# A change to a kernel

A Trainium2 kernel in Tile for eight cores. Each change is traced through the code before it is run; then its result is given, and at the end why.

## The inputs

From the reference program:

~~~python
kernel_name = 'mk_vit_tower_d1_tok_img1024_r4_1e751f'
~~~

The reference program's inputs, by name, type and shape, before any split over the cores:

~~~text
x: bfloat16 [2, 1, 1024, 256]
L0_tok_W1: bfloat16 [256, 128]
L0_tok_b1: bfloat16 [128]
L0_tok_W2: bfloat16 [128, 1]
L0_tok_b2: bfloat16 [1]
L0_attn_W_kv: bfloat16 [256, 64]
L0_attn_g_kv: bfloat16 [64]
L0_attn_W_kdec: bfloat16 [64, 256]
L0_attn_W_vdec: bfloat16 [64, 256]
L0_attn_W_q: bfloat16 [256, 128]
L0_attn_W_qdec: bfloat16 [128, 256]
L0_attn_W_krope: bfloat16 [256, 512]
L0_attn_W_qrope: bfloat16 [128, 512]
L0_attn_W_o: bfloat16 [256, 256]
L0_ffn_gate_weight: bfloat16 [8, 256]
L0_ffn_gate_up_proj: bfloat16 [8, 512, 256]
L0_ffn_down_proj: bfloat16 [8, 256, 256]
L0_ffn_similarity_matrix: bfloat16 [8, 8]
~~~

## The kernel

This version passes the check below.

~~~python
import numpy as np
import concourse.bass as bass
from concourse import mybir
BF = mybir.dt.bfloat16
F32 = mybir.dt.float32
U32 = mybir.dt.uint32
ALU = mybir.AluOpType
ACT = mybir.ActivationFunctionType
ENG = mybir.EngineType
AX = mybir.AxisListType
GROUPS = [list(range(8))]
def input_shard_spec():
    heads = ("core_b", "hbm")
    every = ("core_a", "core_b", "hbm")
    return {
        "x": ("core_a", None, None, None),
        "L0_attn_W_kdec": (None, heads),
        "L0_attn_W_vdec": (None, heads),
        "L0_attn_W_qdec": (None, heads),
        "L0_attn_W_krope": (None, heads),
        "L0_attn_W_qrope": (None, heads),
        "L0_ffn_gate_up_proj": (every, None, None),
        "L0_ffn_down_proj": (every, None, None),
    }
def _rope_table():
    inv = 1.0 / 10000.0 ** (np.arange(0, 32, 2, dtype=np.float32) / 32)
    fr = np.outer(np.arange(1024, dtype=np.float32), inv)
    emb = np.concatenate([fr, fr], -1)
    cos = np.tile(np.cos(emb).T, (4, 1))
    sin = np.tile(np.sin(emb).T, (4, 1))
    return np.stack([cos, sin], 1).astype(np.float32)
def _pair_perms():
    p = np.zeros((128, 2, 2, 128), np.float32)
    for h in range(4):
        for d in range(32):
            dst = 64 * (h % 2) + d
            p[32 * h + d, h // 2, 0, dst] = 1.0
            if d < 16:
                p[32 * h + d + 16, h // 2, 1, dst] = -1.0
            else:
                p[32 * h + d - 16, h // 2, 1, dst] = 1.0
    return p.reshape(128, 512)
def drain(*gens):
    for g in gens:
        for _ in g:
            pass
def chain(*gens):
    for g in gens:
        yield from g
def weave(main, bg, n=1):
    for _ in main:
        for _ in range(n):
            next(bg, None)
def kernel(tc, ins, outs):
    import ml_dtypes
    nc = tc.nc
    out = outs[0]
    x = ins["x"]
    SC = float(48.0 ** -0.5)
    eye = np.eye(128, dtype=np.float32)
    blk = np.kron(np.eye(2), np.ones((64, 64))).astype(np.float32)
    tri = -1.0e30 * np.tril(np.ones((128, 128), np.float32), -1)
    cb = np.concatenate([eye, blk, tri, _pair_perms()], 1).astype(ml_dtypes.bfloat16)
    cb_d = nc.inline_tensor(cb, name="consts_bf")
    cs_d = nc.inline_tensor(_rope_table().astype(ml_dtypes.bfloat16), name="rope_cs")
    cf = np.concatenate([eye, np.tile(np.arange(8, dtype=np.float32), (128, 1))], 1)
    cf_d = nc.inline_tensor(cf.astype(np.float32), name="consts_f32")
    bm = np.zeros((2, 128, 2), np.float32)
    bm[0, :, 0] = 1.0
    bm[1, :, 1] = 1.0
    bm_d = nc.inline_tensor(bm, name="batch_mask")
    with (
        tc.sbuf_pool(name="cst", bufs=1) as cst,
        tc.sbuf_pool(name="per", bufs=1) as per,
        tc.sbuf_pool(name="wrk", bufs=2) as wrk,
        tc.sbuf_pool(name="pp", bufs=4) as pp,
        tc.psum_pool(name="ps_s", bufs=2) as ps_s,
        tc.psum_pool(name="ps_o", bufs=1) as ps_o,
        tc.psum_pool(name="ps_m", bufs=3) as ps_m,
    ):
        def mtile(shape, dt=F32):
            return ps_m.tile(shape, dt, name="m", tag="m")
        def stile():
            return ps_s.tile([128, 2, 512], F32, name="s", tag="s")
        nc.scalar.preload_act_table_set("natural_log_exp_and_others")
        xs = [per.tile([128, 4, 256], BF, name=f"xs{c}") for c in range(2)]
        def load_x(c, lo, n, eng):
            r0 = c * 512 + lo * 128
            eng.dma_start(out=xs[c][:, lo:lo + n, :],
                          in_=x[0, 0, r0:r0 + 128 * n, :].rearrange("(t p) d -> p t d", p=128))
        load_x(0, 0, 2, nc.sync)
        cbt = cst.tile([128, 896], BF, name="cbt")
        nc.scalar.dma_start(out=cbt[:, 0:384], in_=cb_d[:, 0:384])
        load_x(0, 2, 2, nc.sync)
        idb, blkones, trim = cbt[:, 0:128], cbt[:, 128:256], cbt[:, 256:384]
        perm = cbt[:, 384:896].rearrange("p (a b m) -> p a b m", a=2, b=2)
        w_q = cst.tile([128, 2, 128], BF, name="w_q")
        nc.scalar.dma_start(out=w_q[:], in_=ins["L0_attn_W_q"][:, :].rearrange("(k p) f -> p k f", p=128))
        w_kv = cst.tile([128, 2, 64], BF, name="w_kv")
        nc.sync.dma_start(out=w_kv[:], in_=ins["L0_attn_W_kv"][:, :].rearrange("(k p) f -> p k f", p=128))
        w_kr = cst.tile([128, 2, 128], BF, name="w_kr")
        nc.scalar.dma_start(out=w_kr[:], in_=ins["L0_attn_W_krope"][:, :].rearrange("(k p) f -> p k f", p=128))
        w_qr = cst.tile([128, 128], BF, name="w_qr")
        nc.sync.dma_start(out=w_qr[:], in_=ins["L0_attn_W_qrope"][:, :])
        cs = [cst.tile([128, 2, 512], BF, name=f"cs{c}") for c in range(2)]
        nc.scalar.dma_start(out=cs[0][:], in_=cs_d[:, :, 0:512])
        nc.sync.dma_start(out=cbt[:, 384:896], in_=cb_d[:, 384:896])
        w_kd0 = cst.tile([64, 64], BF, name="w_kd0")
        nc.gpsimd.dma_start(out=w_kd0[:], in_=ins["L0_attn_W_kdec"][:, :])
        w_qd0 = cst.tile([128, 64], BF, name="w_qd0")
        nc.gpsimd.dma_start(out=w_qd0[:], in_=ins["L0_attn_W_qdec"][:, :])
        gkv0 = cst.tile([128, 1], BF, name="gkv0")
        for hf in range(2):
            nc.gpsimd.dma_start(out=gkv0[64 * hf:64 * hf + 64, :], in_=ins["L0_attn_g_kv"][:].rearrange("(p o) -> p o", o=1))
        w_vd = cst.tile([64, 64], BF, name="w_vd")
        nc.gpsimd.dma_start(out=w_vd[:], in_=ins["L0_attn_W_vdec"][:, :])
        load_x(1, 0, 4, nc.sync)
        nc.sync.dma_start(out=cs[1][:], in_=cs_d[:, :, 512:1024])
        wgu = per.tile([128, 4, 256], BF, name="wgu")
        nc.sync.dma_start(out=wgu[:], in_=ins["L0_ffn_gate_up_proj"][0].rearrange("(t p) h -> p t h", p=128))
        wdn = per.tile([128, 2, 256], BF, name="wdn")
        nc.sync.dma_start(out=wdn[:], in_=ins["L0_ffn_down_proj"][0].rearrange("(t p) f -> p t f", p=128))
        gw = cst.tile([8, 256], BF, name="gw")
        nc.sync.dma_start(out=gw[:], in_=ins["L0_ffn_gate_weight"][:, :])
        pid = nc.sync.partition_id()
        bmask = cst.tile([128, 2], F32, name="bmask")
        nc.sync.dma_start(out=bmask[:], in_=bm_d[bass.ds(pid // 4, 1), :, :].rearrange("o p b -> (o p) b"))
        w_o = cst.tile([128, 2, 256], BF, name="w_o")
        nc.sync.dma_start(out=w_o[:], in_=ins["L0_attn_W_o"][:, :].rearrange("(k p) f -> p k f", p=128))
        xres = []
        for c in range(2):
            t = per.tile([128, 256], BF, name=f"xres{c}")
            nc.sync.dma_start(out=t[:], in_=x[0, 0, bass.ds((pid % 4) * 128 + c * 512, 128), :])
            xres.append(t)
        cft = cst.tile([128, 136], F32, name="cft")
        nc.sync.dma_start(out=cft[:], in_=cf_d[:, :])
        idf, iota8 = cft[:, 0:128], cft[:, 128:136]
        sim0 = cst.tile([8, 8], BF, name="sim0")
        nc.sync.dma_start(out=sim0[:], in_=ins["L0_ffn_similarity_matrix"][:, :])
        w_kd = cst.tile([64, 2, 2, 64], BF, name="w_kd")
        w_qd = cst.tile([128, 2, 2, 64], BF, name="w_qd")
        V = [per.tile([128, 4, 4, 17], BF, name=f"V{c}") for c in range(2)]
        KH = [per.tile([128, 4, 512], BF, name=f"KH{c}") for c in range(2)]
        zb = cst.tile([128, 512], BF, name="zb")
        nc.vector.memset(zb[:], 0.0)
        nc.vector.memset(w_kd[:], 0.0)
        nc.vector.memset(w_qd[:], 0.0)
        for v in V:
            nc.vector.memset(v[:, :, :, 16:17], 1.0)
        eps5 = cst.tile([128, 1], F32, name="eps5")
        nc.vector.memset(eps5[:], 1e-5)
        eps6 = cst.tile([128, 1], F32, name="eps6")
        nc.vector.memset(eps6[:], 1e-6)
        ones_f = cst.tile([128, 128], F32, name="ones_f")
        nc.vector.memset(ones_f[:], 1.0)
        e_base = cst.tile([128, 8], F32, name="e_base")
        nc.gpsimd.memset(e_base[:], float(np.e))
        mhalf = cst.tile([128, 1], F32, name="mhalf")
        nc.gpsimd.memset(mhalf[:], -0.5)
        nc.gpsimd.tensor_copy(w_kd[:, :, :, 32:48], w_kd0[:].rearrange("p (a b s) -> p a b s", a=2, b=2))
        nc.gpsimd.tensor_copy(w_qd[:, :, :, 32:48], w_qd0[:].rearrange("p (a b s) -> p a b s", a=2, b=2))
        for hh in range(2):
            nc.vector.memset(KH[0][64 - 64 * hh:128 - 64 * hh, hh::2, :], 0.0)
        gkv = cst.tile([128, 1], F32, name="gkv")
        nc.gpsimd.tensor_copy(gkv[:], gkv0[:])
        for hh in range(2):
            nc.gpsimd.memset(KH[1][64 - 64 * hh:128 - 64 * hh, hh::2, :], 0.0)
        wall = per.tile([128, 8, 1536], BF, name="wall")
        gateT = cst.tile([128, 2, 8], F32, name="gateT")
        gsum = cst.tile([128, 8], F32, name="gsum")
        idm = cst.tile([128, 2, 128], BF, name="idm")
        K1 = cst.tile([8, 8], F32, name="K1")
        K2 = cst.tile([8, 8], F32, name="K2")
        mine = per.tile([128, 1536], BF, name="wmine")
        def expert_t(n):
            tp = mtile([128, 512], BF)
            for t in range(4):
                if n < 2:
                    src = wgu[:, t, 128 * n:128 * n + 128]
                else:
                    src = wdn[:, t % 2, 128 * (t // 2):128 * (t // 2) + 128]
                nc.tensor.transpose(tp[:, 128 * t:128 * t + 128], src, idb)
            nc.scalar.copy(mine[:, 512 * n:512 * n + 512], tp[:])
            if n < 2:
                return
            with tc.collective(replica_groups=GROUPS, shared_outs=[wall[:]], sems=1) as cc:
                (sem,) = cc.sems
                inc = cc.remote_dma_broadcast_einops(wall[:], mine[:], remote_sem=sem, repeat="R p f -> S p R f")
                cc.wait_inc(sem, inc, acquire=[wall[:]])
        def experts():
            gt = mtile([128, 2, 8], BF)
            for k in range(2):
                nc.tensor.transpose(gt[:, k, :], gw[:, 128 * k:128 * k + 128], idb[0:8, 0:8])
            nc.vector.tensor_copy(gateT[:], gt[:])
            for b in range(2):
                nc.vector.tensor_scalar(idm[:, b, :], idb, bmask[:, b:b + 1], None, op0=ALU.mult)
            yield
            gp = mtile([128, 8])
            for k in range(2):
                nc.tensor.matmul(gp[:], lhsT=ones_f[:], rhs=gateT[:, k, :], start=(k == 0), stop=(k == 1))
            nc.vector.tensor_scalar(gsum[:], gp[:], -1.0, None, op0=ALU.mult)
            simf = cst.tile([8, 8], F32, name="simf")
            nc.vector.tensor_copy(simf[:], sim0[:])
            nc.vector.scalar_tensor_tensor(K1[:], simf[:], 0.7, simf[:], op0=ALU.is_ge, op1=ALU.mult)
            noti = cst.tile([8, 8], F32, name="noti")
            nc.vector.tensor_scalar(noti[:], idf[0:8, 0:8], -1.0, 1.0, op0=ALU.mult, op1=ALU.add)
            nc.vector.tensor_tensor(K1[:], K1[:], noti[:], op=ALU.mult)
            nc.vector.scalar_tensor_tensor(K1[:], idf[0:8, 0:8], 1.0e30, K1[:], op0=ALU.mult, op1=ALU.add)
            nc.vector.tensor_scalar(K2[:], idf[0:8, 0:8], 0.1, None, op0=ALU.mult)
            yield
        QP = [[per.tile([128, 512], BF, name=f"QP{c}{hp}") for hp in range(2)] for c in range(2)]
        def warm(n, cols=512):
            t = ps_o.tile([128, 512], F32, name="o", tag="o")
            for _ in range(n):
                nc.tensor.matmul(t[:, 0:cols], lhsT=zb[:, 0:128], rhs=zb[:, 0:cols], start=True, stop=True)
        class PhaseA:
            def __init__(self, c):
                self.c = c
                self.pr = {}
                for nm, shp, dt in (("st", [128, 4, 6], F32), ("mv", [128, 4, 2], F32), ("lv", [128, 4], F32),
                                    ("rs", [128, 4], F32), ("xn", [128, 4, 256], BF), ("xnT", [128, 2, 512], BF)):
                    setattr(self, nm, wrk.tile(shp, dt, name=nm))
            def stats(self, hf):
                for t in (2 * hf, 2 * hf + 1):
                    nc.vector.bn_stats(self.st[:, t, :], xs[self.c][:, t, :])
                    nc.vector.bn_aggr(self.mv[:, t, :], self.st[:, t, :])
            def rstd(self, hf, n=2):
                ts = slice(2 * hf, 2 * hf + n)
                nc.scalar.activation(self.lv[:, ts], self.mv[:, ts, 1], ACT.Ln, bias=eps5[:])
                nc.scalar.activation(self.rs[:, ts], self.lv[:, ts], ACT.Exp, scale=-0.5)
            def norm(self, hf, eng):
                for tt in (2 * hf, 2 * hf + 1):
                    eng.tensor_scalar(self.xn[:, tt, :], xs[self.c][:, tt, :], self.mv[:, tt, 0:1],
                                            self.rs[:, tt:tt + 1], op0=ALU.subtract, op1=ALU.mult)
            def trans(self, hf, act):
                tp = mtile([128, 2, 256], BF)
                for t in range(2):
                    for k in range(2):
                        nc.tensor.transpose(tp[:, k, 128 * t:128 * t + 128],
                                            self.xn[:, 2 * hf + t, 128 * k:128 * k + 128], idb)
                dst = self.xnT[:, :, 256 * hf:256 * hf + 256]
                if act:
                    nc.scalar.copy(dst, tp[:])
                else:
                    nc.vector.tensor_copy(dst, tp[:])
            def qc_mm(self):
                self.qcp = mtile([128, 512])
                for k in range(2):
                    nc.tensor.matmul(self.qcp[:], lhsT=w_q[:, k, :], rhs=self.xnT[:, k, :], start=(k == 0), stop=(k == 1))
            def qc_ev(self, act):
                self.qc = wrk.tile([128, 512], BF, name="qc")
                (nc.scalar.copy if act else nc.vector.tensor_copy)(self.qc[:], self.qcp[:])
            def kv_mm(self):
                self.kvp = mtile([128, 256])
                for hf in range(2):
                    for k in range(2):
                        nc.tensor.matmul(self.kvp[64 * hf:64 * hf + 64, :], lhsT=w_kv[:, k, :],
                                         rhs=self.xnT[:, k, 256 * hf:256 * hf + 256], start=(k == 0), stop=(k == 1))
            def kv_sq(self):
                self.sq = wrk.tile([128, 256], BF, name="sq")
                nc.scalar.activation(self.sq[:], self.kvp[:], ACT.Square)
            def ss_mm(self):
                self.ssp = mtile([128, 256])
                nc.tensor.matmul(self.ssp[:], lhsT=blkones, rhs=self.sq[:], start=True, stop=True)
            def kv_rms(self):
                lkv = wrk.tile([128, 256], F32, name="lkv")
                nc.scalar.activation(lkv[:], self.ssp[:], ACT.Ln, scale=1.0 / 64, bias=eps6[:])
                self.rkv = wrk.tile([128, 256], F32, name="rkv")
                nc.scalar.activation(self.rkv[:], lkv[:], ACT.Exp, scale=-0.5)
            def kv_norm(self):
                self.kvn = wrk.tile([64, 512], BF, name="kvn")
                for hf in range(2):
                    hs = slice(64 * hf, 64 * hf + 64)
                    nc.vector.scalar_tensor_tensor(self.kvn[:, 256 * hf:256 * hf + 256], self.kvp[hs, :],
                                                   gkv[hs, 0:1], self.rkv[hs, :], op0=ALU.mult, op1=ALU.mult)
            def rope_mm(self, name, a=None):
                a = mtile([128, 512])[:] if a is None else a
                ops = [(w_qr[:], self.qc[:])] if name == "q" else [(w_kr[:, k, :], self.xnT[:, k, :]) for k in range(2)]
                for i, (w, r) in enumerate(ops):
                    nc.tensor.matmul(a, lhsT=w, rhs=r, start=(i == 0), stop=(i == len(ops) - 1))
                setattr(self, "a" + name, a)
            def rope_t(self, name):
                t = wrk.tile([128, 2, 512], BF, name="t" + name)
                nc.vector.tensor_tensor(t[:], getattr(self, "a" + name).unsqueeze(1).broadcast_to([128, 2, 512]),
                                        cs[self.c][:], op=ALU.mult)
                setattr(self, "t" + name, t)
            def pair_mm(self, name, hp, dst=None):
                wc = (w_qd if name == "q" else w_kd)[:, hp].rearrange("p b s -> p (b s)")
                rc = (self.qc if name == "q" else self.kvn)[:]
                t = getattr(self, "t" + name)
                pr = mtile([128, 512])[:] if dst is None else dst
                for s in range(2):
                    nc.tensor.matmul(pr, lhsT=perm[:, hp, s, :], rhs=t[:, s, :], start=(s == 0), stop=False)
                nc.tensor.matmul(pr, lhsT=wc, rhs=rc, start=False, stop=True)
                self.pr[name, hp] = pr
            def pair_ev(self, name, hp, act):
                pr = self.pr[name, hp]
                ev = nc.scalar.copy if act else nc.vector.tensor_copy
                if name == "q":
                    ev(QP[self.c][hp][:], pr)
                else:
                    for hh in range(2):
                        hs = slice(64 * hh, 64 * hh + 64)
                        ev(KH[self.c][hs, 2 * hp + hh, :], pr[hs, :])
            def pair(self, name, hp, act, dst):
                self.pair_mm(name, hp, dst)
                self.pair_ev(name, hp, act)
            def vals(self, act):
                vp = mtile([128, 4, 64])
                for t in range(4):
                    nc.tensor.matmul(vp[:, t, :], lhsT=self.kvn[:, 128 * t:128 * t + 128], rhs=w_vd[:], start=True, stop=True)
                (nc.scalar.copy if act else nc.vector.tensor_copy)(
                    V[self.c][:, :, :, 0:16], vp[:].rearrange("p t (h s) -> p t h s", h=4))
        def phase_a0(A, B):
            A.stats(0)
            A.rstd(0)
            A.stats(1)
            A.rstd(1)
            A.norm(0, nc.vector)
            A.trans(0, True)
            A.norm(1, nc.vector)
            warm(2)
            A.trans(1, False)
            warm(3)
            sa, sb = stile()[:, 0, :], stile()[:, 0, :]
            A.kv_mm()
            A.rope_mm("k", sa)
            A.qc_mm()
            B.stats(0)
            A.kv_sq()
            A.qc_ev(True)
            A.ss_mm()
            A.rope_mm("q", sb)
            A.kv_rms()
            A.rope_t("k")
            for k in range(2):
                expert_t(k)
            warm(2)
            A.kv_norm()
            A.rope_t("q")
            sa = stile()[:, 0, :]
            A.pair_mm("k", 0)
            A.pair_ev("k", 0, True)
            A.pair_mm("k", 1, sa)
            A.pair_ev("k", 1, True)
            expert_t(2)
            sb = stile()[:, 0, :]
            A.pair_mm("q", 0)
            A.pair_mm("q", 1, sb)
            A.pair_ev("q", 0, False)
            A.pair_ev("q", 1, False)
            A.vals(True)
            B.stats(1)
            B.rstd(0, 4)
        def phase_a1(B):
            B.norm(0, nc.vector)
            B.norm(1, nc.vector)
            yield
            B.trans(0, False)
            B.trans(1, False)
            yield
            B.kv_mm()
            B.qc_mm()
            yield
            B.qc_ev(False)
            B.kv_sq()
            yield
            B.rope_mm("q")
            B.ss_mm()
            yield
            B.rope_t("q")
            yield
            B.kv_rms()
            B.kv_norm()
            yield
            B.pair_mm("q", 0)
            B.pair_mm("q", 1)
            yield
            B.pair_ev("q", 0, True)
            B.pair_ev("q", 1, False)
            yield
            B.rope_mm("k")
            yield
            B.rope_t("k")
            yield
            yield
            for hp in range(2):
                B.pair_mm("k", hp)
                yield
                B.pair_ev("k", hp, False)
            B.vals(False)
            yield
        rcv = [per.tile([128, 8, 64], BF, name=f"rcv{c}") for c in range(2)]
        def attn(c):
            o = ps_o.tile([128, 16, 17], F32, name="o", tag="o")
            nk = 4 * (c + 1)
            units = [(i, hp) for i in range(nk) for hp in range(2)]
            offs = lambda i: 128 * (i % 4) if i // 4 == c else 0
            ss = {}
            def scores(u):
                i, hp = units[u]
                ci, ti, off = i // 4, i % 4, offs(i)
                s = stile()
                for hh in range(2):
                    diag = ci == c
                    if diag:
                        nc.tensor.matmul(s[:, hh, off:off + 128], lhsT=idb, rhs=trim, start=True, stop=False,
                                         skip_group_check=True)
                    nc.tensor.matmul(s[:, hh, off:512], lhsT=KH[ci][:, 2 * hp + hh, 128 * ti:128 * ti + 128],
                                     rhs=QP[c][hp][:, off:512], start=not diag, stop=True, skip_group_check=True)
                ss[u] = s
            scores(0)
            scores(1)
            for u, (i, hp) in enumerate(units):
                ci, ti, off = i // 4, i % 4, offs(i)
                s = ss.pop(u)
                p = pp.tile([128, 2, 512], BF, name="p", tag="p")
                nc.scalar.activation(p[:, :, off:512], s[:, :, off:512], ACT.Exp, scale=SC)
                if u + 2 < len(units):
                    scores(u + 2)
                for qt in range(off // 128, 4):
                    for hh in range(2):
                        h = 2 * hp + hh
                        nc.tensor.matmul(o[:, 4 * qt + h, :], lhsT=p[:, hh, 128 * qt:128 * qt + 128],
                                         rhs=V[ci][:, ti, h, :], start=(u == 0 and qt == 0 and hh == 0),
                                         stop=(i == nk - 1), skip_group_check=True)
                yield
            attn_o[c] = o
        attn_o = {}
        def send_o(c):
            o = attn_o[c]
            rcp = wrk.tile([128, 16], F32, name="rcp")
            nc.vector.reciprocal(rcp[:], o[:, :, 16])
            snd = per.tile([128, 8, 64], BF, name=f"snd{c}")
            for b in range(2):
                nc.vector.tensor_tensor(
                    snd[:, 4 * b:4 * b + 4, :].rearrange("p t (h d) -> p (t h) d", h=4), o[:, :, 0:16],
                    rcp[:].unsqueeze(2).broadcast_to([128, 16, 16]), op=ALU.mult)
            with tc.collective(replica_groups=GROUPS, shared_outs=[rcv[c][:]], sems=1) as cc:
                (sem,) = cc.sems
                inc = cc.remote_dma_broadcast_einops(rcv[c][:], snd[:], remote_sem=sem, rearrange="R p S f -> S p R f")
                cc.wait_inc(sem, inc, acquire=[rcv[c][:]])
        hres = [per.tile([128, 256], F32, name=f"h{g}") for g in range(2)]
        xT = [per.tile([128, 2, 128], BF, name=f"x2T{g}") for g in range(2)]
        oh1 = [per.tile([128, 8], F32, name=f"oh{g}") for g in range(2)]
        aT = [per.tile([8, 128], F32, name=f"aT{g}") for g in range(2)]
        keep = {}
        def post(g):
            tp = mtile([128, 2, 128])
            for k in range(2):
                for b in range(2):
                    nc.tensor.matmul(tp[:, k, :], lhsT=rcv[g][:, 4 * b + 2 * k:4 * b + 2 * k + 2, :].rearrange("p r f -> p (r f)"),
                                     rhs=idm[:, b, :], start=(b == 0), stop=(b == 1))
            attT = wrk.tile([128, 2, 128], BF, name="attT")
            nc.vector.tensor_copy(attT[:], tp[:])
            yield
            op = mtile([128, 256])
            nc.tensor.matmul(op[:], lhsT=idb, rhs=xres[g][:], start=True, stop=False)
            for k in range(2):
                nc.tensor.matmul(op[:], lhsT=attT[:, k, :], rhs=w_o[:, k, :], start=False, stop=(k == 1))
            hp_ = mtile([128, 2, 128])
            for m in range(2):
                ms = slice(128 * m, 128 * m + 128)
                nc.tensor.matmul(hp_[:, m, :], lhsT=xres[g][:, ms], rhs=idb, start=True, stop=False)
                for k in range(2):
                    nc.tensor.matmul(hp_[:, m, :], lhsT=w_o[:, k, ms], rhs=attT[:, k, :], start=False, stop=(k == 1))
            st = wrk.tile([128, 6], F32, name="st2")
            mv = wrk.tile([128, 2], F32, name="mv2")
            nc.vector.bn_stats(st[:], op[:])
            nc.vector.bn_aggr(mv[:], st[:])
            ve = wrk.tile([128, 1], F32, name="ve")
            nc.vector.tensor_scalar(ve[:], mv[:, 1:2], 1e-5, None, op0=ALU.add)
            rs = wrk.tile([128, 1], F32, name="rs2")
            nc.gpsimd.tensor_tensor(rs[:], ve[:], mhalf[:], op=ALU.pow)
            hT = wrk.tile([128, 2, 128], F32, name="hT")
            nc.vector.tensor_copy(hT[:], hp_[:])
            yield
            yield
            lp = mtile([128, 8])
            for k in range(2):
                nc.tensor.matmul(lp[:], lhsT=hT[:, k, :], rhs=gateT[:, k, :], start=(k == 0), stop=(k == 1))
            xn = wrk.tile([128, 256], BF, name="xn2")
            nc.vector.tensor_scalar(xn[:], op[:], mv[:, 0:1], rs[:], op0=ALU.subtract, op1=ALU.mult)
            yield
            nc.scalar.copy(hres[g][:], op[:])
            xp = mtile([128, 2, 128], BF)
            for k in range(2):
                nc.tensor.transpose(xp[:, k, :], xn[:, 128 * k:128 * k + 128], idb)
            nc.vector.tensor_copy(xT[g][:], xp[:])
            yield
            lg = wrk.tile([128, 8], F32, name="lg")
            nc.vector.scalar_tensor_tensor(lg[:], gsum[:], mv[:, 0:1], lp[:], op0=ALU.mult, op1=ALU.add)
            m8 = wrk.tile([128, 8], F32, name="m8")
            i8 = wrk.tile([128, 8], U32, name="i8")
            nc.vector.max(m8[:], lg[:])
            nc.vector.max_index(i8[:], m8[:], lg[:])
            idx = wrk.tile([128, 2], F32, name="idx")
            nc.vector.tensor_copy(idx[:], i8[:, 0:2])
            nc.vector.tensor_scalar(oh1[g][:], iota8, idx[:, 0:1], None, op0=ALU.is_equal)
            keep[g] = (m8, idx, rs)
            yield
        def weights(g):
            m8, idx, rs = keep[g]
            dm = wrk.tile([128, 8], F32, name="dm")
            nc.vector.tensor_scalar(dm[:], m8[:], m8[:, 0:1], rs[:, 0:1], op0=ALU.subtract, op1=ALU.mult)
            ex = wrk.tile([128, 8], F32, name="ex")
            if g == 0:
                yield
                nc.scalar.activation(ex[:], dm[:], ACT.Exp)
            else:
                nc.gpsimd.tensor_tensor(ex[:], e_base[:], dm[:], op=ALU.pow)
            yield
            sm = wrk.tile([128, 1], F32, name="sm")
            nc.vector.reduce_sum(sm[:], ex[:], axis=AX.X)
            s2 = wrk.tile([128, 1], F32, name="s2")
            nc.vector.tensor_tensor(s2[:], ex[:, 0:1], ex[:, 1:2], op=ALU.add)
            dn = wrk.tile([128, 1], F32, name="dn")
            nc.vector.scalar_tensor_tensor(dn[:], sm[:], 1e-12, s2[:], op0=ALU.mult, op1=ALU.max)
            rd = wrk.tile([128, 1], F32, name="rd")
            nc.vector.reciprocal(rd[:], dn[:])
            w2 = wrk.tile([128, 2], F32, name="w2")
            nc.vector.tensor_scalar(w2[:], ex[:, 0:2], rd[:, 0:1], None, op0=ALU.mult)
            a2 = wrk.tile([128, 8], F32, name="a2")
            nc.vector.tensor_scalar(a2[:], iota8, idx[:, 1:2], w2[:, 1:2], op0=ALU.is_equal, op1=ALU.mult)
            a = wrk.tile([128, 8], F32, name="a")
            nc.vector.scalar_tensor_tensor(a[:], oh1[g][:], w2[:, 0:1], a2[:], op0=ALU.mult, op1=ALU.add)
            ap_ = mtile([8, 128])
            nc.tensor.transpose(ap_[:], a[:], idf)
            nc.vector.tensor_copy(aT[g][:], ap_[:])
            yield
        call = per.tile([8, 8, 8], F32, name="call")
        R = per.tile([8, 8], F32, name="Rmap")
        def counts():
            cp = mtile([8, 8])
            for g in range(2):
                nc.tensor.matmul(cp[:], lhsT=ones_f[:, 0:8], rhs=oh1[g][:], start=(g == 0), stop=(g == 1))
            cnt = per.tile([8, 8], F32, name="cnt")
            nc.vector.tensor_copy(cnt[:], cp[:])
            with tc.collective(replica_groups=GROUPS, shared_outs=[call[:]], sems=1) as cc:
                (sem,) = cc.sems
                inc = cc.remote_dma_broadcast_einops(call[:], cnt[:], remote_sem=sem, repeat="R p f -> S p R f")
                cc.wait_inc(sem, inc, acquire=[call[:]])
            yield
        def reroute():
            tot = wrk.tile([8, 8], F32, name="tot")
            nc.vector.reduce_sum(tot[:], call[:].rearrange("p r f -> p f r"), axis=AX.X)
            sm = wrk.tile([8, 8], F32, name="simm")
            nc.vector.scalar_tensor_tensor(sm[:], tot[:], 0.5, K1[:], op0=ALU.is_gt, op1=ALU.mult)
            nc.vector.tensor_tensor(sm[:], sm[:], K2[:], op=ALU.add)
            b8 = wrk.tile([8, 8], F32, name="b8")
            bi = wrk.tile([8, 8], U32, name="bi")
            nc.vector.max(b8[:], sm[:])
            nc.vector.max_index(bi[:], b8[:], sm[:])
            bj = wrk.tile([8, 1], F32, name="bj")
            nc.vector.tensor_copy(bj[:], bi[:, 0:1])
            nc.vector.tensor_scalar(R[:], iota8[0:8, :], bj[:, 0:1], None, op0=ALU.is_equal)
            yield
        cw = [per.tile([128, 8], BF, name=f"cw{g}") for g in range(2)]
        def combine_w(g):
            cp = mtile([128, 8])
            nc.tensor.matmul(cp[:], lhsT=aT[g][:], rhs=R[:], start=True, stop=True)
            nc.vector.tensor_copy(cw[g][:], cp[:])
            yield
        class Moe:
            def __init__(self, g, ys):
                self.g, self.ys, self.t, self.hm, self.yp, self.sg = g, ys, {}, {}, {}, {}
            def gu(self, j):
                t = self.t[j] = stile()
                for ee in range(2):
                    for ft in range(4):
                        for k in range(2):
                            c0 = 512 * k + 128 * ft
                            nc.tensor.matmul(t[:, ee, 128 * ft:128 * ft + 128], lhsT=wall[:, 2 * j + ee, c0:c0 + 128],
                                             rhs=xT[self.g][:, k, :], start=(k == 0), stop=(k == 1))
            def act(self, j):
                self.sg[j] = wrk.tile([128, 2, 256], BF, name="sg")
                nc.scalar.activation(self.sg[j][:], self.t[j][:, :, 0:256], ACT.Silu)
            def mul(self, j):
                self.hm[j] = wrk.tile([128, 2, 256], BF, name="hm")
                nc.vector.tensor_tensor(self.hm[j][:], self.sg[j][:], self.t[j][:, :, 256:512], op=ALU.mult)
            def down(self, j):
                yp = self.yp[j] = mtile([128, 2, 256])
                for ee in range(2):
                    for kf in range(2):
                        c0 = 1024 + 256 * kf
                        nc.tensor.matmul(yp[:, ee, :], lhsT=self.hm[j][:, ee, 128 * kf:128 * kf + 128],
                                         rhs=wall[:, 2 * j + ee, c0:c0 + 256], start=(kf == 0), stop=(kf == 1))
            def save(self, j):
                nc.scalar.copy(self.ys[:, 2 * j:2 * j + 2, :], self.yp[j][:])
        def finish(g, ob):
            oall = per.tile([128, 8, 256], BF, name=f"oall{g}")
            with tc.collective(replica_groups=GROUPS, shared_outs=[oall[:]], sems=1) as cc:
                (sem,) = cc.sems
                inc = cc.remote_dma_broadcast_einops(oall[:], ob[:], remote_sem=sem, repeat="R p f -> S p R f")
                cc.wait_inc(sem, inc, acquire=[oall[:]])
            ov = out[:, :, :].rearrange("b (c j p) d -> c p b j d", c=2, p=128)[g]
            iv = oall[:].rearrange("p (b j) d -> p b j d", b=2)
            for b, eng in ((0, nc.sync), (1, nc.scalar if g == 1 else nc.sync)):
                eng.dma_start(out=ov[:, b], in_=iv[:, b])
        ys0 = per.tile([128, 8, 256], BF, name="ys0")
        ys1 = per.tile([128, 8, 256], BF, name="ys1")
        ob = [per.tile([128, 256], BF, name=f"ob{g}") for g in range(2)]
        def diag(g):
            dg = wrk.tile([128, 8, 128], BF, name="dg")
            nc.vector.tensor_tensor(dg[:], idb.unsqueeze(1).broadcast_to([128, 8, 128]),
                                    cw[g][:].unsqueeze(2).broadcast_to([128, 8, 128]), op=ALU.mult)
            return dg
        def combine(g, ys, dg):
            cp = mtile([128, 256])
            for e in range(8):
                nc.tensor.matmul(cp[:], lhsT=dg[:, e, :], rhs=ys[:, e, :], start=(e == 0), stop=(e == 7))
            nc.vector.tensor_tensor(ob[g][:], cp[:], hres[g][:], op=ALU.add)
            finish(g, ob[g])
        with tc.manual_schedule(engines={ENG.PE, ENG.Activation, ENG.DVE}):
            A, B = PhaseA(0), PhaseA(1)
            warm(10)
            phase_a0(A, B)
            bg = chain(phase_a1(B), experts())
            weave(attn(0), bg, 1)
            next(bg)
            at1 = attn(1)
            next(at1)
            send_o(0)
            w0 = weights(0)
            bg = chain(bg, post(0))
            weave(at1, bg, 1)
            drain(bg)
            next(w0)
            next(w0)
            m0, m1 = Moe(0, ys0), Moe(1, ys1)
            nc.scalar.preload_act_table_set("silu_and_others")
            m0.gu(0)
            m0.gu(1)
            send_o(1)
            p1 = post(1)
            m0.act(0)
            m0.mul(0)
            next(p1)
            m0.act(1)
            m0.gu(2)
            m0.down(0)
            next(p1)
            m0.mul(1)
            m0.save(0)
            m0.gu(3)
            m0.down(1)
            m0.act(2)
            next(p1)
            next(p1)
            m0.save(1)
            m0.mul(2)
            m0.act(3)
            next(p1)
            m0.down(2)
            m0.mul(3)
            m1.gu(0)
            m0.down(3)
            m0.save(2)
            m0.save(3)
            next(p1)
            drain(w0)
            drain(counts())
            m1.gu(1)
            m1.act(0)
            m1.mul(0)
            w1 = weights(1)
            next(w1)
            m1.act(1)
            m1.gu(2)
            m1.down(0)
            m1.mul(1)
            m1.save(0)
            m1.act(2)
            drain(w1)
            m1.gu(3)
            m1.down(1)
            m1.mul(2)
            m1.save(1)
            m1.act(3)
            drain(reroute(), combine_w(0))
            d0 = diag(0)
            m1.mul(3)
            m1.down(2)
            m1.save(2)
            drain(combine_w(1))
            d1 = diag(1)
            m1.down(3)
            m1.save(3)
            combine(0, ys0, d0)
            combine(1, ys1, d1)
~~~

## The check

Each version is built for the chip and then run in the instruction-level simulator with its race detector on. The run must end, and the outputs must be finite and agree with the reference within bounds. A version can fail by a data race, a semaphore race, a deadlock, NaN or inf, wrong values, a read of memory that it has not written, or a refusal by the build. The simulator fills memory that was never written with NaN and refuses most reads of bytes that still belong to an earlier tile. Tile gives a tile its slot at its first write; tiles of one tag take their slots in the order in which the code first writes them, while other ready work may be reordered; a deadlock over slots is found when the kernel is built. The race detector takes semaphore waits and drains, with what follows from them, as order. Queue order serves between TensorE's matmuls and transposes, except in the row-tile case below; on another engine it does not order a compute instruction's write after an earlier compute instruction's read, whatever the distance. It also counts as data races, when nothing orders them, two engines on one PSUM bank and 32-partition quadrant, reads included; two matmuls from different row tiles of one tiling mode into one bank and quadrant; and two Pool instructions in which different Q7 cores both read or both write the same 16 partitions, the cores being counted from each operand's start partition. A wait on an engine's compute instruction covers its earlier compute instructions. Most reads of SBUF or PSUM bytes last written under another tensor's name are refused, padding included.

## Change 1, to the kernel above

~~~diff
--- before.py
+++ after.py
@@ -390,6 +390,7 @@
                 B.pair_ev("k", hp, False)
             B.vals(False)
             yield
+        oh1 = [per.tile([128, 9], F32, name=f"oh{g}") for g in range(2)]
         rcv = [per.tile([128, 8, 64], BF, name=f"rcv{c}") for c in range(2)]
         def attn(c):
             o = ps_o.tile([128, 16, 17], F32, name="o", tag="o")
@@ -426,11 +427,17 @@
                                          stop=(i == nk - 1), skip_group_check=True)
                 yield
             attn_o[c] = o
-        attn_o = {}
+        attn_o, attn_den = {}, {}
+        def health(c):
+            ok = wrk.tile([128, 16], F32, name="ok")
+            nc.vector.tensor_scalar(ok[:], attn_den[c], 1e-18, None, op0=ALU.is_ge)
+            nc.vector.scalar_tensor_tensor(ok[:], attn_den[c], 1e18, ok[:], op0=ALU.is_le, op1=ALU.mult)
+            nc.vector.reduce_sum(oh1[c][:, 8:9], ok[:], axis=AX.X)
         def send_o(c):
             o = attn_o[c]
             rcp = wrk.tile([128, 16], F32, name="rcp")
             nc.vector.reciprocal(rcp[:], o[:, :, 16])
+            attn_den[c] = o[:, :, 16]
             snd = per.tile([128, 8, 64], BF, name=f"snd{c}")
             for b in range(2):
                 nc.vector.tensor_tensor(
@@ -442,7 +449,6 @@
                 cc.wait_inc(sem, inc, acquire=[rcv[c][:]])
         hres = [per.tile([128, 256], F32, name=f"h{g}") for g in range(2)]
         xT = [per.tile([128, 2, 128], BF, name=f"x2T{g}") for g in range(2)]
-        oh1 = [per.tile([128, 8], F32, name=f"oh{g}") for g in range(2)]
         aT = [per.tile([8, 128], F32, name=f"aT{g}") for g in range(2)]
         keep = {}
         def post(g):
@@ -496,7 +502,7 @@
             nc.vector.max_index(i8[:], m8[:], lg[:])
             idx = wrk.tile([128, 2], F32, name="idx")
             nc.vector.tensor_copy(idx[:], i8[:, 0:2])
-            nc.vector.tensor_scalar(oh1[g][:], iota8, idx[:, 0:1], None, op0=ALU.is_equal)
+            nc.vector.tensor_scalar(oh1[g][:, 0:8], iota8, idx[:, 0:1], None, op0=ALU.is_equal)
             keep[g] = (m8, idx, rs)
             yield
         def weights(g):
@@ -523,18 +529,19 @@
             a2 = wrk.tile([128, 8], F32, name="a2")
             nc.vector.tensor_scalar(a2[:], iota8, idx[:, 1:2], w2[:, 1:2], op0=ALU.is_equal, op1=ALU.mult)
             a = wrk.tile([128, 8], F32, name="a")
-            nc.vector.scalar_tensor_tensor(a[:], oh1[g][:], w2[:, 0:1], a2[:], op0=ALU.mult, op1=ALU.add)
+            nc.vector.scalar_tensor_tensor(a[:], oh1[g][:, 0:8], w2[:, 0:1], a2[:], op0=ALU.mult, op1=ALU.add)
             ap_ = mtile([8, 128])
             nc.tensor.transpose(ap_[:], a[:], idf)
             nc.vector.tensor_copy(aT[g][:], ap_[:])
             yield
-        call = per.tile([8, 8, 8], F32, name="call")
+        call = per.tile([8, 8, 9], F32, name="call")
         R = per.tile([8, 8], F32, name="Rmap")
+        flag = per.tile([1, 1], U32, name="flag")
         def counts():
-            cp = mtile([8, 8])
+            cp = mtile([8, 9])
             for g in range(2):
                 nc.tensor.matmul(cp[:], lhsT=ones_f[:, 0:8], rhs=oh1[g][:], start=(g == 0), stop=(g == 1))
-            cnt = per.tile([8, 8], F32, name="cnt")
+            cnt = per.tile([8, 9], F32, name="cnt")
             nc.vector.tensor_copy(cnt[:], cp[:])
             with tc.collective(replica_groups=GROUPS, shared_outs=[call[:]], sems=1) as cc:
                 (sem,) = cc.sems
@@ -542,10 +549,10 @@
                 cc.wait_inc(sem, inc, acquire=[call[:]])
             yield
         def reroute():
-            tot = wrk.tile([8, 8], F32, name="tot")
+            tot = wrk.tile([8, 9], F32, name="tot")
             nc.vector.reduce_sum(tot[:], call[:].rearrange("p r f -> p f r"), axis=AX.X)
             sm = wrk.tile([8, 8], F32, name="simm")
-            nc.vector.scalar_tensor_tensor(sm[:], tot[:], 0.5, K1[:], op0=ALU.is_gt, op1=ALU.mult)
+            nc.vector.scalar_tensor_tensor(sm[:], tot[:, 0:8], 0.5, K1[:], op0=ALU.is_gt, op1=ALU.mult)
             nc.vector.tensor_tensor(sm[:], sm[:], K2[:], op=ALU.add)
             b8 = wrk.tile([8, 8], F32, name="b8")
             bi = wrk.tile([8, 8], U32, name="bi")
@@ -554,6 +561,7 @@
             bj = wrk.tile([8, 1], F32, name="bj")
             nc.vector.tensor_copy(bj[:], bi[:, 0:1])
             nc.vector.tensor_scalar(R[:], iota8[0:8, :], bj[:, 0:1], None, op0=ALU.is_equal)
+            nc.vector.tensor_scalar(flag[:], tot[0:1, 8:9], 8.0 * 2 * 128 * 16 - 0.5, None, op0=ALU.is_lt)
             yield
         cw = [per.tile([128, 8], BF, name=f"cw{g}") for g in range(2)]
         def combine_w(g):
@@ -600,6 +608,64 @@
         ys0 = per.tile([128, 8, 256], BF, name="ys0")
         ys1 = per.tile([128, 8, 256], BF, name="ys1")
         ob = [per.tile([128, 256], BF, name=f"ob{g}") for g in range(2)]
+        def true_max():
+            onesb = cst.tile([2, 512], BF, name="onesb")
+            nc.vector.memset(onesb[:], 1.0)
+            mx = per.tile([128, 2, 4, 4], F32, name="mx")
+            for c in range(2):
+                for qt in range(4):
+                    for h in range(4):
+                        lhs = QP[c][h // 2][:, 128 * qt:128 * qt + 128]
+                        s = stile()
+                        for ci in range(c + 1):
+                            n = 512 if ci < c else 128 * (qt + 1)
+                            nc.tensor.matmul(s[:, ci, 0:n], lhsT=lhs, rhs=KH[ci][:, h, 0:n], start=True, stop=(ci < c),
+                                             skip_group_check=True)
+                        nc.tensor.matmul(s[:, c, n - 128:n], lhsT=trim, rhs=idb, start=False, stop=True,
+                                         skip_group_check=True)
+                        m2 = wrk.tile([128, 2], F32, name="m2")
+                        for ci in range(c + 1):
+                            n = 512 if ci < c else 128 * (qt + 1)
+                            nc.vector.tensor_reduce(m2[:, ci:ci + 1], s[:, ci, 0:n], axis=AX.X, op=ALU.max)
+                        if c == 1:
+                            nc.vector.tensor_tensor(mx[:, c, qt, h:h + 1], m2[:, 0:1], m2[:, 1:2], op=ALU.max)
+                        else:
+                            nc.vector.tensor_copy(mx[:, c, qt, h:h + 1], m2[:, 0:1])
+            hl = per.tile([128, 32, 2], BF, name="hl")
+            mf = mx[:].rearrange("p c t h -> p (c t h)")
+            hi = wrk.tile([128, 32], BF, name="mhi")
+            nc.vector.tensor_copy(hi[:], mf)
+            nc.vector.tensor_scalar(hl[:, :, 0], hi[:], -1.0, None, op0=ALU.mult)
+            nc.vector.tensor_tensor(hl[:, :, 1], hi[:], mf, op=ALU.subtract)
+            tp = mtile([64, 128], BF)
+            nc.tensor.transpose(tp[:], hl[:].rearrange("p a b -> p (a b)"), idb)
+            mt = per.tile([64, 128], BF, name="mt")
+            nc.vector.tensor_copy(mt[:], tp[:])
+            for c in range(2):
+                for h in range(4):
+                    r = 64 * (h % 2) + 48
+                    nc.sync.dma_start(out=KH[c][r:r + 2, h, :], in_=onesb[:])
+                    for qt in range(4):
+                        i = 2 * (16 * c + 4 * qt + h)
+                        nc.sync.dma_start(out=QP[c][h // 2][r:r + 2, 128 * qt:128 * qt + 128], in_=mt[i:i + 2, :])
+        def shifted():
+            true_max()
+            for c in range(2):
+                drain(attn(c))
+                send_o(c)
+            for g in range(2):
+                drain(post(g), weights(g))
+            drain(counts(), reroute())
+            for g, ys in enumerate((ys0, ys1)):
+                m = Moe(g, ys)
+                for j in range(4):
+                    m.gu(j)
+                    m.act(j)
+                    m.mul(j)
+                    m.down(j)
+                    m.save(j)
+                drain(combine_w(g))
+                combine(g, ys, diag(g))
         def diag(g):
             dg = wrk.tile([128, 8, 128], BF, name="dg")
             nc.vector.tensor_tensor(dg[:], idb.unsqueeze(1).broadcast_to([128, 8, 128]),
@@ -635,6 +701,8 @@
             p1 = post(1)
             m0.act(0)
             m0.mul(0)
+            health(0)
+            health(1)
             next(p1)
             m0.act(1)
             m0.gu(2)
@@ -688,3 +756,6 @@
             m1.save(3)
             combine(0, ys0, d0)
             combine(1, ys1, d1)
+        need = nc.values_load(flag[0:1, 0:1], min_val=0, max_val=1)
+        with tc.If(need > 0):
+            shifted()
~~~

### Trace

1. The hunks in order.
- `oh1` moves above `rcv` and becomes `[128, 9]` F32, pool `per`.
- `attn_den` is added. `health(c)` reads `attn_den[c]` three-operand style into `ok` (`wrk`) and writes `oh1[c][:, 8:9]`. `send_o` stores `attn_den[c] = o[:, :, 16]`, a PSUM view of tag `o`.
- The old `oh1` line goes. `post` and `weights` use `oh1[g][:, 0:8]`.
- `call`, `cp`, `cnt` and `tot` grow to 9 columns. `flag` `[1, 1]` U32 is new and is written in `reroute`.
- `true_max` and `shifted` are added. They use tags `s` and `m`, DMAs into `KH` and `QP`, and a second run of attention and MoE.
- `health(0)` and `health(1)` are called after `m0.mul(0)`.
- `values_load(flag)` and `tc.If(need > 0)` come after the manual schedule.

2. `oh1` with nine columns. `oh1[g][:, 0:8]` is written in `post(g)` and column 8 in `health(g)`. The count matmul reads all nine: `lhsT=ones_f[:, 0:8], rhs=oh1[g][:]`. `drain(counts())` stands after both `health` calls and after the last `next(p1)`, so both parts have a writer under the same name. `cp` is `[8, 9]`, 36 bytes in one bank. No NaN enters here.

3. Flag arithmetic. With healthy sums `ok` adds to 16 per partition. Over 128 partitions and two chunks that is 4096 per core, and over eight ranks in `call` it is 32768. The threshold is 8·2·128·16 − 0.5 = 32767.5, so `is_lt` gives 0. Every core forms the same total, so all cores would take the same branch. All the numbers are exact in fp32. The count closes.

4. `health` operands. `tensor_scalar(ok[:], attn_den[c], ...)` has one PSUM input. `scalar_tensor_tensor(ok[:], attn_den[c], 1e18, ok[:])` has one PSUM tensor and one SBUF tensor. The Trainium skill's PSUM page allows a VectorE instruction at most one PSUM tensor input, and this keeps to it. `ok` in and out is elementwise on one tile. The operands are legal.

5. Who owns the bytes of `attn_den[0]` when `health(0)` reads them? `attn(c)` makes `o = ps_o.tile([128, 16, 17], F32, name="o", tag="o")`, and `ps_o` has `bufs=1`. The tile is 16·17·4 = 1088 bytes, padded to one bank. `warm` uses the same tag. Hence a single slot serves, in order, the `warm` tiles, o(0) and o(1).
First writes: o(0) in the first trip of `weave(attn(0), bg, 1)`; o(1) in `next(at1)`, at u = 0, qt = 0, hh = 0. The latter can be given the slot only once o(0) is released, after all its accessors.

6. Accessors of o(0) before the change. PE writes it in 8 units, i = 0..3 with hp = 0, 1. DVE reads it in `send_o(0)`: the reciprocal and two `tensor_tensor` for b = 0, 1. `next(at1)` is written before `send_o(0)`, yet the wait is only PE on DVE: the first `o` matmul of `attn(1)` waits for the last multiply of `send_o(0)`. DVE reaches that multiply without anything from o(1). So the old order closes.

7. Accessors of o(0) after the change: the same, plus `health(0)`, which reads `attn_den[0]` twice. Where is it on DVE? The code order is `send_o(0)`, the woven `post(0)` and the rest of `at1`, `drain(bg)`, `next(w0)` twice, `m0.gu(0)`, `m0.gu(1)`, `send_o(1)`, `m0.act(0)`, `m0.mul(0)`, `health(0)`. All of this is inside `tc.manual_schedule(engines={ENG.PE, ENG.Activation, ENG.DVE})`, so DVE keeps that order and `health(0)` cannot be lifted ahead.

8. The cycle, with the instructions:
- PE: the first matmul into o(1) (unit 0 of `attn(1)`) waits for the slot, that is for o(0)'s release, which waits for `health(0)`.
- DVE: `health(0)` stands behind `nc.vector.reciprocal(rcp[:], o[:, :, 16])` of `send_o(1)`.
- That reciprocal reads o(1), which needs the 16 units of `attn(1)` on PE, the first of which is the blocked matmul.
So PE waits for DVE and DVE waits for PE. A second link exists as well: `m0.mul(0)`, before `health(0)` on DVE, reads `m0.gu(0)`, which PE issues after `attn(1)`.

9. Could the slot be reused early, giving a stale read instead? The release depends on every accessor of the tile, and step 6 shows that accesses written after the next tile's first write in code count, since `send_o(0)` is one. With one buffer there is no other slot. Storing the view in `attn_den` copies nothing; no SBUF copy of the denominators is made. The suspicion holds and becomes a slot deadlock, found at build.

10. `health(1)`. Its read of o(1) alone would be harmless up to here, as the next taker of tag `o` is `attn(0)` inside `shifted`, after the whole schedule.

11. `true_max`. `s` holds two banks, and for c = 1 bank 0 gets keys 0..511 and bank 1 gets 128·(qt+1). `start=True, stop=(ci < c)` is followed by the mask matmul `lhsT=trim, rhs=idb` into `s[:, c, n - 128:n]`. The transposed `trim` masks key above query, which is the right triangle. `m2` column 1 is written only when c = 1 and read only then.
The first DMA targets rows 48..49 for even h and 112..113 for odd h, which lie in zero padding left by `w_kd` and `w_qd`. `i` tops out at 2·(16+12+3) = 62, so `mt[62:64]` is in bounds.

12. `shifted` uses collectives inside an `If`. Whether the builder takes them there is left out of the printed lines. Nothing certain arises from it.

13. Weighing. Every other changed access found a writer, a legal engine and matching shapes. The fault that does not depend on timing is step 8: `health(0)` keeps the only `o` slot alive past `send_o(1)`, while `attn(1)` needs that slot to feed `send_o(1)`. The schedule fixes both engine orders, so the build should report a deadlock before any numbers are produced. A build refusal over the `If` body is a lesser possibility.

Verdict before the run: it deadlocks (chance of passing: 3 in 100).

### Result

The version deadlocked.

~~~text
concourse.bass_interp.DeadlockException: Deadlock detected!
Tile o_527 (needed by I-539, InstMatmult from kernel.py::425) is waiting for a slot of tag 'o' (without tag= or offset=, a tile's tag is its name) of pool 'ps_o' (bufs=1); all of that tag's slots are held by o_379.
If the tiles on a line above must be live at the same time, raise bufs= for their tag or give some of them another tag.
Core 0, ins I-540, InstMatmult from kernel.py::425 deadlocked waiting for instruction I-539, InstMatmult from kernel.py::425 to start in instruction I-540
Core 0, ins I-541, InstMatmult from kernel.py::425 deadlocked waiting for instruction I-539, InstMatmult from kernel.py::425 to start in instruction I-541
Core 0, ins I-543, InstMatmult from kernel.py::425 deadlocked waiting for instruction I-539, InstMatmult from kernels/tile_own_1
~~~

## Trying a fix

Step 8 found it: `o_527`, needed by matmul I-539, is `attn(1)`'s tile, and `o_379`, holding the only `ps_o` slot, is `attn(0)`'s. Copying `attn_den[c]` to SBUF in `send_o` frees both chunks' tiles and leaves the `health` calls in place.

~~~diff
--- before.py
+++ after.py
@@ -438,5 +438,7 @@
             rcp = wrk.tile([128, 16], F32, name="rcp")
             nc.vector.reciprocal(rcp[:], o[:, :, 16])
-            attn_den[c] = o[:, :, 16]
+            den = per.tile([128, 16], F32, name=f"den{c}")
+            nc.vector.tensor_copy(den[:], o[:, :, 16])
+            attn_den[c] = den[:]
             snd = per.tile([128, 8, 64], BF, name=f"snd{c}")
             for b in range(2):
~~~

The last DVE read of o(0) is now in `send_o(0)`, ahead of anything that needs o(1), so the old order closes. The two `den` tiles add 128 bytes per partition. Inside `shifted`, `den0` and `den1` are taken again after `health` has read the first ones. What remains is a fault the deadlock hid: the collectives and DMAs in the `If` body, or its build. The healthy total 32768 should skip that body at run time. Chance of passing: 77 in 100.

The patched version passed the check.

The run confirms that the slot cycle is gone and that no other fault stopped the check; the patched version was not run on a chip. The patch cures the fault, drops no part of the change and adds one small DVE copy per `send_o`. Calling `health(c)` inside `send_o` is another place to mend. The pass does not show which way `need` went, so it proves nothing of the values from `shifted`, nor of the second use of `den0` and `den1` there at run time.

## Why change 1 failed

A tag with one buffer admits no second live tile, and a stored view keeps its tile alive until the last read through it. The rule comes from how slots are released: only after every accessor of the tile. Before the change `send_o(0)` held the last reads of the first tile, and DVE could reach them without anything from the second; nothing later looked at the denominators in PSUM. After the change `health(0)` held the last read, and DVE has it behind the reciprocal of `send_o(1)`, which reads the second tile.

On a chip. The build stops while the instructions are being ordered, so no program exists and nothing reaches a chip.

The trace in hindsight. The verdict before the run was right, and steps 7 and 8 decided it. Step 1 is loose in "three-operand style": `health` uses one `tensor_scalar`, one `scalar_tensor_tensor` and one `reduce_sum`, and only the middle one takes two tensors. The recounted 1088 bytes, 16 units of `attn(1)`, total 32768 and index limit 62 hold. Step 12 left the collectives inside `tc.If` open; the patched version keeps that branch and passed, so the build accepts it. Whether `shifted` computes correctly when entered is not shown by anything printed.

To carry over. When a change stores a view of a tile for a later reader, find that tile's tag and `bufs`, then check whether the new reader stands, by a fixed engine order or by its data, behind work that needs the later tile which is to take the same slot.
